# A change to a kernel

A Trainium2 kernel in raw Bass for eight cores. Each change is traced through the code before it is run; then its result is given, and at the end why.

## The inputs

From the reference program:

~~~python
kernel_name = 'mk_adaln_d1_jaxref_2048_d534ad'
def setup_inputs(seed: int = 0):
    np.random.seed(seed)
    _w = jnp.asarray
    def _L0_attn_setup():
        import jax, jax.numpy as jnp
        import numpy as np
        B, S, DIM = (2, 2048, 2048)
        NUM_HEADS, HEAD_DIM, KV_PER = (16, 128, 1)
        NUM_KV = NUM_HEADS * KV_PER
        QKV_OUT = (NUM_HEADS + 2 * NUM_KV) * HEAD_DIM
        key = jax.random.key(seed)
        k1, k2, k3 = jax.random.split(key, 3)
        x = jax.random.normal(k1, (B, S, DIM), dtype=jnp.float32)
        w_qkv = jax.random.normal(k2, (DIM, QKV_OUT), dtype=jnp.float32) * DIM ** (-0.5)
        w_out = jax.random.normal(k3, (NUM_HEADS * HEAD_DIM, DIM), dtype=jnp.float32) * (NUM_HEADS * HEAD_DIM) ** (-0.5)
        return {'x': x, 'w_qkv': w_qkv, 'w_out': w_out}
    _L0_attn_in = _L0_attn_setup()
    def _L0_ffn_setup():
        import jax, jax.numpy as jnp
        import numpy as np
        BLOCK_SIZE = 128
        TOP_K = 16
        key = jax.random.key(seed)
        ks = jax.random.split(key, 6)
        B, S, D = (4, 2048, 2048)
        I, R, NB = (8192, 128, 64)
        s = lambda k, shape, fan_in: jax.random.normal(k, shape, jnp.float32) * (1.0 / np.sqrt(fan_in))
        return {'x': jax.random.normal(ks[0], (B, S, D), jnp.float32), 'gate_w': s(ks[1], (I, D), D), 'up_w': s(ks[2], (I, D), D), 'down_w': s(ks[3], (D, I), I), 'router_w1': s(ks[4], (R, D), D), 'router_w2': s(ks[5], (NB, R), R)}
    _L0_ffn_in = _L0_ffn_setup()
    _L0_c = _w((lambda *s: np.random.randn(*s).astype(np.float32) * 0.05)(8, 2048))
    _L0_wmod = _w((lambda *s: np.random.randn(*s).astype(np.float32) * 0.05)(2048, 6 * 2048) * (2048 ** -0.5))
    _d = {
        "L0_attn_x": _L0_attn_in["x"],
        "L0_attn_w_qkv": _L0_attn_in["w_qkv"],
        "L0_attn_w_out": _L0_attn_in["w_out"],
        "L0_ffn_gate_w": _L0_ffn_in["gate_w"],
        "L0_ffn_up_w": _L0_ffn_in["up_w"],
        "L0_ffn_down_w": _L0_ffn_in["down_w"],
        "L0_ffn_router_w1": _L0_ffn_in["router_w1"],
        "L0_ffn_router_w2": _L0_ffn_in["router_w2"],
        "L0_c": _L0_c,
        "L0_wmod": _L0_wmod,
    }
    _x0 = _d["L0_attn_x"]
    _d["L0_attn_x"] = jax.random.normal(jax.random.fold_in(jax.random.key(seed), 1), (8, 2048, 2048), dtype=_x0.dtype)
    del _x0
    return _d
~~~

## The kernel

This version passes the check below. Parts that the changes do not touch are left out, as marked.

~~~python
import numpy as np
import concourse.bass as bass
import concourse.mybir as mybir
from concourse.bass_utils import run_bass_kernel_spmd
F32 = mybir.dt.float32
BF16 = mybir.dt.bfloat16
AF = mybir.ActivationFunctionType
OP = mybir.AluOpType
AX = mybir.AxisListType.X
S, D, NT, NDC, H, I, NB = 2048, 2048, 16, 16, 16, 8192, 64
EXP_BIAS = -12.0
QK_SCALE = 1.0 / 128.0 ** 0.5
NSLOT = H * 32
GRP = 8
NGRP = NB // GRP
class Chain:
    def __init__(self, e, sem):
        self.e, self.sem, self.n = e, sem, 0
    def step(self, ins):
        ins.then_inc(self.sem, 1)
        self.n += 1
    def last(self):
        if self.n:
            self.e.wait_ge(self.sem, self.n)
LATE = {450: ("q", 15, 0, 4), 454: ("k", 15, 0, 4), 458: ("k", 15, 1, 4), 462: ("k", 15, 2, 4),
        466: ("k", 15, 3, 8), 474: ("q", 15, 1, 8), 482: ("q", 15, 2, 8), 490: ("q", 15, 3, 8)}
class Fills:
# ... lines 28 to 46 left out
    def take(self):
        self.n += 1
        return self.n - 1
    @staticmethod
    def has_tr(s):
        return s % 8 == 2 and s >= 10
    @staticmethod
    def tr_of(s):
        return (s - 10) // 8
    @staticmethod
    def at(s):
        h, r = divmod(s, 32)
        j = r // 2
        if h >= 14:
            return LATE[s][:3] if s in LATE else None
        if j % 2 == 1:
            return "v", h // 2 + 1, (h % 2) * 8 + j // 2
        j //= 2
        return ("q" if j < 4 else "k"), h + 1, j % 4
    @staticmethod
    def work(s):
        if s < 448:
            return Fills.at(s - s % 2) + (8 * (s % 2), 8 * (s % 2) + 8)
        for s0 in LATE:
            kind, a, b, n = LATE[s0]
            if s0 <= s < s0 + n:
                return kind, a, b, (s - s0) * 16 // n, (s - s0 + 1) * 16 // n
        return None
    @staticmethod
    def piece(s):
        k = {0: 0, 2: 1, 3: 2, 4: 3, 6: 4}.get(s % 8)
        return None if k is None or 5 * (s // 8) + k >= 256 else 5 * (s // 8) + k
    def w_last(self, w):
        return (self.q if w % 2 == 0 else self.k)[w // 2, 3]
FILL = Fills()
def ffn_round(r):
    if r < 9:
        return divmod(r, 3)
    if r < 12:
        return r - 9, 3
    G, q = divmod(r, 32)
    if q < 20:
        return divmod(r, 4)
    strip, b = divmod(q - 20, 3)
    return GRP * G + 5 + b, strip
def down_before(r):
    G, q = divmod(r, 32)
    if q >= 26:
        return ((G, q - 26),)
    if G and q in (1, 2):
        return ((G - 1, q + 5),)
    return ()
def first_dcs(step):
    return range((step - 6) * 8 // 5, (step - 5) * 8 // 5) if step >= 6 else ()
BLOCK_END = {}
for _r in range(4 * NB):
    BLOCK_END[ffn_round(_r)[0]] = _r
def build_nc():
    nc = bass.Bass("TRN2", target_bir_lowering=False)
    x_hbm = nc.dram_tensor("x", [S, D], F32, kind="ExternalInput").ap()
    c_h = nc.dram_tensor("c", [1, D], F32, kind="ExternalInput").ap()
    wmp_h = nc.dram_tensor("wmod_first", [2 * D, D], F32, kind="ExternalInput").ap()
    wmod_h = nc.dram_tensor("wmod", [4 * D, D], F32, kind="ExternalInput").ap()
    wqk_h = nc.dram_tensor("wqk", [H * 2 * 128, D], F32, kind="ExternalInput").ap()
    wv_h = nc.dram_tensor("wv", [8 * 128, 2 * D], F32, kind="ExternalInput").ap()
    wout_h = nc.dram_tensor("w_out", [4 * 128, 8192], F32, kind="ExternalInput").ap()
    wgu_h = nc.dram_tensor("wgu", [I, 2 * D], F32, kind="ExternalInput").ap()
    wd_h = nc.dram_tensor("wd", [I, D], F32, kind="ExternalInput").ap()
    r1_h = nc.dram_tensor("r1T", [128, D], F32, kind="ExternalInput").ap()
    r2_h = nc.dram_tensor("r2T", [128, NB], F32, kind="ExternalInput").ap()
    y_hbm = nc.dram_tensor("y", [S, D], F32, kind="ExternalOutput").ap()
    acc_h = nc.dram_tensor("acc", [S, D], F32, kind="Internal").ap()
    vec_h = nc.dram_tensor("vec", [2, D], F32, kind="Internal").ap()
    maskT_h = nc.dram_tensor("maskT", [NB, S], BF16, kind="Internal").ap()
    def alloc(name, shape, dt):
        return nc.alloc_sbuf_tensor(name, shape, dt).ap()
    g_rows = alloc("g_rows", [32, 128], F32)
    ident = alloc("ident", [128, 128], BF16)
    identf = alloc("identf", [128, 128], F32)
    r2T = alloc("r2T_sb", [128, NB], F32)
    modv = alloc("modv", [128, 96], F32)
# ... lines 128 to 139 left out
    m8 = alloc("m8", [128, 8], F32)
    R1 = alloc("R1", [128, 32768], BF16)
    R2 = alloc("R2", [128, 32768], BF16)
    M = alloc("M", [128, 37952], BF16)
    PS = nc.alloc_psum_tensor("PS", [128, 4096], F32).ap()
    def bank(i):
        return PS[:, 512 * i:512 * (i + 1)]
    def bankb(i):
        return bank(i).bitcast(BF16)
    def mb(byte, n):
        return M[:, byte // 2:byte // 2 + n]
    def mf(byte, n):
        return M[:, byte // 2:byte // 2 + 2 * n].bitcast(F32)
    hT = R1.rearrange("p (s c t) -> p s c t", s=4, c=16)
    combT = R2.rearrange("p (c t) -> p c t", c=16)
    h2T = combT
    x_a = [R2[:, 4096 * j:4096 * (j + 1)].bitcast(F32) for j in range(8)]
    x_a += [R1[:, 24576 + 4096 * j:28672 + 4096 * j].bitcast(F32) for j in range(2)]
    x_a += [mf(59520, 2048), mf(67712, 2048)]
    pt = [mb(2048 * j, 1024) for j in range(2)]
# ... lines 160 to 163 left out
    wqk = [mb(39040 + 4096 * j, 2048).rearrange("p (c j) -> p c j", c=16) for j in range(3)]
    wv = [mb(51328 + 8192 * j, 4096).rearrange("p (c j) -> p c j", c=16) for j in range(2)]
    wm = [mb(67712 + 1024 * j, 512) for j in range(4)]
    silu_rep = mb(71808, 2048)
    wm_p = [mb(4096 + 4096 * j, 2048).rearrange("p (c j) -> p c j", c=16) for j in range(8)]
    c_rep = x_a[4]
    c_rows = parts[0:32, 0:128]
    xs = [mf(b, 2048) for b in (51328, 59520, 4096, 20480, 12288)]
    ga_rep = mf(39040, 2048)
    lo = [mb(47232 + 1024 * j, 512) for j in range(4)]
    f32b = [mf(2048 * j, 512) for j in range(2)]
    r1f = xs[1]
    r1hi = mb(67712, 2048).rearrange("p (c j) -> p c j", c=16)
    r1lo = mb(71808, 2048).rearrange("p (c j) -> p c j", c=16)
    rr = mf(32832, 512)
    lg = mf(34880, 256)
    lz = mf(35904, 64)
    lz2 = mf(36160, 64)
    mask_tm = mb(36416, 256)
    mask_fm = mb(36928, 512)[0:64, :]
    wo = [R1[:, 8192 * j:8192 * (j + 1)].rearrange("p (c j) -> p c j", c=16) for j in range(4)]
    gu = [R1[:, 4096 * j:4096 * (j + 1)].rearrange("p (a c j) -> p a c j", a=2, c=16) for j in range(3)]
    hid = R1[:, 16384:32768].rearrange("p (b t) -> p b t", b=GRP)
    mrep = [mb(39040 + 1024 * j, 512) for j in range(8)]
    sil = [mb(28736 + 1024 * j, 512) for j in range(2)]
    um = [mb(30784 + 1024 * j, 512) for j in range(2)]
    wd = [mb(b + 4096 * j, 2048) for b in (4096, 51328) for j in range(4)]
    ys = [mf(20480, 2048), R1[:, 12288:16384].bitcast(F32), mf(67712, 2048)]
    gb_rep = [mf(0, 1024), mf(47232, 1024)]
    def sem(name):
        return nc.alloc_semaphore(name)
    s_gi, s_mk4 = sem("gp_init"), sem("mask_part")
    s_con, s_one, s_c, s_cc, s_r2 = sem("con"), sem("ones"), sem("c_in"), sem("c_col_in"), sem("r2_in")
    s_dv = sem("dve_step")
    s_silu, s_ct = sem("silu_c"), sem("c_tr")
    s_wmp = [sem(f"wmp_in{j}") for j in range(8)]
    s_wm = [sem(f"wm_in{j}") for j in range(4)]
    s_mod, s_ca1, s_stt = sem("mod"), sem("ca1"), sem("mod_piece")
    s_xa = [sem(f"x_in{j}") for j in range(12)]
    s_var, s_rt, s_ln, s_xh = sem("ln_var"), sem("ln_root"), sem("ln_stat"), sem("xhat")
    s_t, s_ta, s_td = sem("x_tr"), sem("x_ev_act"), sem("x_ev_dve")
    s_wqk = [sem(f"wqk_in{j}") for j in range(3)]
    s_wv = [sem(f"wv_in{j}") for j in range(2)]
    s_u, s_ue = sem("fill_mm"), sem("fill_ev")
    s_s, s_exp, s_pv, s_cst = sem("s_mm"), sem("exp"), sem("pv_mm"), sem("norm")
    s_gc, s_vec, s_ga, s_gb = sem("gate_cols"), sem("vec_out"), sem("ga_in"), sem("gb_in")
    s_cb1 = sem("cb1")
    s_wo = [sem(f"wo_in{j}") for j in range(4)]
    s_r1, s_r1s = sem("r1_in"), sem("r1_split")
    s_op, s_x1 = sem("op_mm"), sem("x1")
    s_xs = [sem(f"xs_in{j}") for j in range(5)]
    s_xo = [sem(f"x1_out{j}") for j in range(5)]
    s_var2, s_rt2, s_ln2, s_xh2 = sem("ln2_var"), sem("ln2_root"), sem("ln2_stat"), sem("xhat2")
    s_t2, s_f, s_hi, s_lo = sem("h2_tr"), sem("h2_f32"), sem("h2_hi"), sem("h2_lo")
    s_z, s_rr, s_lg, s_mk = sem("rz_mm"), sem("rr"), sem("lg_mm"), sem("mask")
    s_mt, s_mf, s_mo = sem("mask_tr"), sem("mask_fm"), sem("mask_out")
    s_mr = [sem(f"mrep_in{j}") for j in range(8)]
    s_gu = [sem(f"gu_in{j}") for j in range(3)]
    s_wd = [sem(f"wd_in{j}") for j in range(8)]
    s_g, s_up, s_si, s_um, s_hid = sem("g_mm"), sem("u_mm"), sem("silu"), sem("um"), sem("hid")
    s_dn, s_y, s_yl = sem("dn_mm"), sem("y_add"), sem("y_last")
    s_yi = [sem(f"y_in{j}") for j in range(3)]
    s_yo = [sem(f"y_out{j}") for j in range(3)]
    def pe_fill(e, u, kind, a, b, first, last):
        dst = bank(6 + u % 2)
        if first == 0:
            if u >= 2:
                e.wait_ge(s_ue, u - 1)
            if kind == "v":
                e.wait_ge(s_wv[a % 2], 16 * (a // 2 + 1))
            else:
                w = 2 * a + (kind == "k")
                e.wait_ge(s_wqk[w % 3], 16 * (w // 3 + 1))
        for dc in range(first, last):
            if kind == "v":
                mm = e.matmul(dst[:, 0:256], hT[:, b // 4, dc, (b % 4) * 128:(b % 4) * 128 + 128], wv[a % 2][:, dc, :],
                              start=(dc == 0), stop=(dc == 15))
            else:
                w = 2 * a + (kind == "k")
                mm = e.matmul(dst, wqk[w % 3][:, dc, :], hT[:, b, dc, :],
                              start=(dc == 0), stop=(dc == 15))
        if last == 16:
            mm.then_inc(s_u, 1)
    def pe_gate_tr(e):
        u = FILL.gate
        e.wait_ge(s_ue, u - 1)
        e.wait_ge(s_gc, 2)
        e.matmul(bank(6 + u % 2)[0:32, 0:128], gcol, identf, start=True, stop=True, is_transpose=True
                 ).then_inc(s_u, 1)
    def pe_head_tr(e, qi):
        u = FILL.tr[qi]
        e.wait_ge(s_ue, u - 1)
        e.wait_ge(s_cst, qi + 1)
        for st in range(4):
            mm = e.matmul(bankb(6 + u % 2)[:, st * 128:(st + 1) * 128],
                          cst[qi % 2][:, st * 128:(st + 1) * 128], ident,
                          start=(st == 0), stop=(st == 3), is_transpose=True)
        mm.then_inc(s_u, 1)
    def pe_x_tr(e, t, strip, dc):
        bk = t % 4 if t >= 48 else t % 2
        if t in (50, 51):
            e.wait_ge(s_ue, 4)
        elif t >= 2:
            back = t - 4 if t >= 52 else t - 2
            e.wait_ge(s_ta if t % 2 == 0 else s_td, back // 2 + 1)
        for k in range(4):
            i = 4 * strip + k
            if dc == 0:
                e.wait_ge(s_xh, i + 1)
            mm = e.matmul(bank(bk)[:, k * 128:(k + 1) * 128], x_a[i % 12][:, dc * 128:(dc + 1) * 128],
                          identf, start=(k == 0), stop=(k == 3), is_transpose=True)
        mm.then_inc(s_t, 1)
    def pe_mod(e, dc):
        if dc >= 2:
            e.wait_ge(s_ca1, dc - 1)
        for half in range(2):
            m = 2 * dc + half
            e.wait_ge(s_wmp[m % 8], 16 * (m // 8 + 1))
            for kc in range(16):
                mm = e.matmul(bank(6 + dc % 2)[:, half:half + 1], wm_p[m % 8][:, kc, :], silu_col[:, kc:kc + 1],
                              start=(half == 0 and kc == 0), stop=(kc == 15), skip_group_check=True)
        mm.then_inc(s_mod, 1)
    def pe_first_fills(e, dc):
        if dc == 0:
            e.wait_ge(s_wv[0], 16)
            e.wait_ge(s_wqk[0], 16)
            e.wait_ge(s_wqk[1], 16)
        e.wait_ge(s_ta if dc % 2 == 0 else s_td, 3 * dc // 2 + 1)
        for k in range(4):
            mm = e.matmul(bank(2 + k // 2)[:, (k % 2) * 256:(k % 2) * 256 + 256],
                          hT[:, 0, dc, k * 128:(k + 1) * 128], wv[0][:, dc, :],
                          start=(dc == 0 and k % 2 == 0), stop=(dc == 15), skip_group_check=True)
            if dc == 15:
                mm.then_inc(s_u, 1)
        for k in range(2):
            mm = e.matmul(bank(4 + k), wqk[k][:, dc, :], hT[:, 0, dc, :], start=(dc == 0), stop=(dc == 15))
            if dc == 15:
                mm.then_inc(s_u, 1)
    def pe_scores(e, s):
        h, r = divmod(s, 32)
        q, g = divmod(r, 8)
        if s >= 2:
            e.wait_ge(s_exp, s - 1)
        if g == 0:
            e.wait_ge(s_ue, FILL.q[h, q] + 1)
        if q == 0 and g % 2 == 0:
            e.wait_ge(s_ue, FILL.k[h, g // 2] + 1)
        for k in range(2):
            t = 2 * g + k
            mm = e.matmul(bank(2 * (s % 2) + k), kT[h % 2][:, t * 128:(t + 1) * 128],
                          qT[h % 2][:, q * 512:(q + 1) * 512], start=True, stop=True)
        mm.then_inc(s_s, 1)
    def pe_values(e, s):
        h, r = divmod(s, 32)
        q, g = divmod(r, 8)
# ... lines 319 to 363 left out
    def pe_logits(e, s):
        e.wait_ge(s_rr, s + 1)
        if s == 0:
            e.wait_ge(s_r2, 16)
            e.wait_ge(s_ue, FILL.n)
        else:
            e.wait_ge(s_mk, s)
        for tt in range(4):
            mm = e.matmul(bank(7)[:, tt * 64:(tt + 1) * 64], rr[:, tt * 128:(tt + 1) * 128], r2T,
                          start=True, stop=True, skip_group_check=True)
        mm.then_inc(s_lg, 1)
    def pe_mask_tr(e, s):
        e.wait_ge(s_mk, s + 1)
        for tt in range(4):
            mm = e.matmul(bankb(6)[0:64, tt * 128:(tt + 1) * 128], mask_tm[:, tt * 64:(tt + 1) * 64], ident,
                          start=(tt == 0), stop=(tt == 3), is_transpose=True)
        mm.then_inc(s_mt, 1)
    def pe_down(e, G, half):
        if G == 0 and half == 0:
            e.wait_ge(s_mf, 4)
        e.wait_ge(s_hid, 32 * G + 23 + 3 * (half // 2))
        for i in range(2 * half, 2 * half + 2):
            for n in range(4):
                k = G * 64 + 4 * i + n
                if k >= 4:
                    e.wait_ge(s_y, k - 3)
                for b in range(GRP):
                    if i == 0 and n == 0:
                        e.wait_ge(s_wd[b], 16 * (G + 1))
                    mm = e.matmul(bank(4 + k % 4), hid[:, b, i * 128:(i + 1) * 128],
                                  wd[b][:, n * 512:(n + 1) * 512], start=(b == 0), stop=(b == GRP - 1))
                mm.then_inc(s_dn, 1)
    def pe(e):
        e.wait_ge(s_con, 4)
        e.wait_ge(s_cc, 32)
        e.matmul(bank(0)[:, 0:32], c_rows, identf[0:32, 0:32], start=True, stop=True, is_transpose=True
                 ).then_inc(s_ct, 1)
        e.wait_ge(s_silu, 1)
        for step in range(NDC):
            pe_mod(e, step)
            for dc in first_dcs(step):
                for strip in range(3):
                    pe_x_tr(e, 3 * dc + strip, strip, dc)
                if dc:
                    pe_first_fills(e, dc - 1)
        pe_first_fills(e, 15)
        e.wait_ge(s_ca1, 16)
        u = 6
        for strip in range(1, 4):
            if strip == 3:
                for dc in range(NDC):
                    pe_x_tr(e, 48 + dc, 3, dc)
            e.wait_ge(s_ta, 32 if strip == 3 else 24)
            e.wait_ge(s_td, 32 if strip == 3 else 24)
            for k in range(4):
                pe_fill(e, u + k, "v", 0, 4 * strip + k, 0, 16)
            pe_fill(e, u + 4, "q", 0, strip, 0, 16)
            pe_fill(e, u + 5, "k", 0, strip, 0, 16)
            u += 6
        e.wait_ge(s_ue, 24)
        e.wait_ge(s_one, 2)
        pe_scores(e, 0)
        for s in range(NSLOT):
            if s + 1 < NSLOT:
                pe_scores(e, s + 1)
            if FILL.has_tr(s):
                pe_head_tr(e, FILL.tr_of(s))
            if s == 448:
                pe_gate_tr(e)
            f = FILL.work(s)
            if f:
                kind, a, b, first, last = f
# ... lines 436 to 438 left out
        for i in range(NT):
            for n in range(4):
# ... lines 441 to 454 left out
                if i >= 4:
# ... lines 456 to 461 left out
                    if i % 4 == 1 and n == 3:
                        pe_mask_tr(e, s)
        for G in range(NGRP):
            for r in range(32 * G, 32 * G + 32):
                for d in down_before(r):
# ... lines 467 to 470 left out
                else:
                    e.wait_ge(s_si, r - 1)
                e.wait_ge(s_gu[b % 3], 16 * (b // 3 + 1))
                e.wait_ge(s_hi, 16 * (strip + 1))
                for dc in range(16):
# ... lines 476 to 483 left out
                for dc in range(16):
                    mm = e.matmul(bank(2 * (r % 2) + 1), gu[b % 3][:, 1, dc, :],
                                  h2T[:, dc, strip * 512:(strip + 1) * 512],
                                  start=(dc == 0), stop=(dc == 15))
                mm.then_inc(s_up, 1)
                if 1 <= r <= 4:
                    for dc in range(4 * r - 4, 4 * r):
# ... lines 491 to 493 left out
                if r == 6:
                    pe_mask_tr(e, 3)
        pe_down(e, NGRP - 1, 6)
        pe_down(e, NGRP - 1, 7)
    def act_root(e, i, var, root):
        o = 8 * (i % 2)
        e.wait_ge(var, i + 1)
        e.activation(lnt[:, o + 1:o + 2], lnt[:, o:o + 1], AF.Sqrt).then_inc(root, 1)
    def act_xhat(e, i):
        if i in (0, 12):
            act_root(e, i, s_var, s_rt)
        if i not in (11, 15):
            act_root(e, i + 1, s_var, s_rt)
        e.wait_ge(s_ln, i + 1)
        e.activation(x_a[i % 12], x_a[i % 12], AF.Identity, scale=rstd[:, i:i + 1], bias=nmr[:, i:i + 1]
                     ).then_inc(s_xh, 1)
    def act_x_ev(e, t, strip, dc):
        e.wait_ge(s_t, t + 1)
        e.wait_ge(s_ca1, dc + 1)
        e.activation(hT[:, strip, dc, :], bank(t % 4 if t >= 48 else t % 2), AF.Identity,
                     scale=ca1[:, dc:dc + 1], bias=modv[:, dc:dc + 1]).then_inc(s_ta, 1)
    def act_fill_ev(e, strip, j):
        u = 6 * strip + j
        e.wait_ge(s_u, u + 1 if strip else (2, 2, 4, 4, 5, 6)[j])
        if strip:
            src = bank(6 + u % 2)
        else:
            src = bank((2, 2, 3, 3, 4, 5)[j])[:, 256 * (j % 2) if j < 4 else 0:]
        if j < 4:
            e.activation(vv[0][:, 4 * strip + j, :, 0:128], src[:, 0:256].rearrange("p (a c) -> p a c", a=2),
                         AF.Copy).then_inc(s_ue, 1)
        else:
            dst = (qT if j == 4 else kT)[0]
            e.activation(dst[:, strip * 512:(strip + 1) * 512], src, AF.Copy).then_inc(s_ue, 1)
    def act_xhat2(e, i):
        e.wait_ge(s_ln2, i + 1)
        e.wait_ge(s_xo[i % 5], 16 * (i // 5 + 1))
        e.activation(xs[i % 5], xs[i % 5], AF.Identity, scale=rstd[:, i:i + 1], bias=nmr[:, i:i + 1]
                     ).then_inc(s_xh2, 1)
    def act_hi(e, s, dc):
        t = 16 * s + dc
        e.wait_ge(s_t2, t + 1)
        if t >= 2:
            e.wait_ge(s_lo, t - 1)
        else:
            e.wait_ge(s_cb1, 1)
        e.activation(f32b[t % 2], bank(4 + t % 2), AF.Identity, scale=cb1[:, dc:dc + 1],
                     bias=modv[:, 48 + dc:49 + dc]).then_inc(s_f, 1)
        e.activation(h2T[:, dc, s * 512:(s + 1) * 512], bank(4 + t % 2), AF.Identity,
                     scale=cb1[:, dc:dc + 1], bias=modv[:, 48 + dc:49 + dc]).then_inc(s_hi, 1)
    def act_rr(e, s):
        e.wait_ge(s_z, 16 * (s + 1))
        if s:
            e.wait_ge(s_lg, s)
        e.activation(rr, bank(6), AF.Silu).then_inc(s_rr, 1)
    def act(e):
        e.wait_ge(s_ct, 1)
        e.activation(silu_col, bank(0)[:, 0:16], AF.Silu).then_inc(s_silu, 1)
        for i in range(12):
            act_xhat(e, i)
        for t in range(0, 48, 2):
            act_x_ev(e, t, t % 3, t // 3)
        for j in range(6):
            act_fill_ev(e, 0, j)
        for j in range(4):
            act_fill_ev(e, 1, j)
        act_xhat(e, 12)
        act_fill_ev(e, 1, 4)
        act_xhat(e, 13)
        act_fill_ev(e, 1, 5)
        act_fill_ev(e, 2, 0)
        act_fill_ev(e, 2, 1)
        act_xhat(e, 14)
        act_fill_ev(e, 2, 2)
        act_fill_ev(e, 2, 3)
        act_xhat(e, 15)
        act_fill_ev(e, 2, 4)
        act_fill_ev(e, 2, 5)
        for dc in range(0, 16, 2):
            act_x_ev(e, 48 + dc, 3, dc)
        for j in range(6):
            act_fill_ev(e, 3, j)
        e.wait_ge(s_c, 16)
        e.activation(silu_rep, c_rep, AF.Silu).then_inc(s_silu, 1)
        for s in range(NSLOT):
            e.wait_ge(s_s, s + 1)
            if s >= 2:
                e.wait_ge(s_pv, s - 1)
            else:
                e.wait_ge(s_con, 5)
            e.activation(pt[s % 2], PS[:, 1024 * (s % 2):1024 * (s % 2) + 1024], AF.Exp,
                         bias=gtmp[:, 31:32], scale=QK_SCALE).then_inc(s_exp, 1)
        for i in range(NT):
            if i >= 4 and i % 4 == 0:
                for dc in range(16):
                    act_hi(e, i // 4 - 1, dc)
            act_root(e, i, s_var2, s_rt2)
            if i >= 4 and i % 4 == 0:
                act_rr(e, i // 4 - 1)
            act_xhat2(e, i)
        for r in range(4 * NB):
            if 2 <= r <= 5:
                for dc in range(4 * r - 8, 4 * r - 4):
                    act_hi(e, 3, dc)
            if r == 5:
                act_rr(e, 3)
            e.wait_ge(s_g, r + 1)
            if r >= 2:
                e.wait_ge(s_hid, r - 1)
            e.activation(sil[r % 2], bank(2 * (r % 2)), AF.Silu).then_inc(s_si, 1)
    def dve_var(e, c, i, done):
        c.last()
        c.step(e.bn_aggr(mv[:, 2 * i:2 * i + 2], bnst))
        c.last()
        o = 8 * (i % 2)
        e.tensor_scalar(lnt[:, o:o + 1], mv[:, 2 * i + 1:2 * i + 2], 1e-5, None, OP.add).then_inc(done, 1)
    def dve_rstd(e, c, i, var, root, done):
        ve, sd, r0, a, b = (lnt[:, 8 * (i % 2) + j:8 * (i % 2) + j + 1] for j in range(5))
        e.wait_ge(root, i + 1)
        c.step(e.reciprocal(r0, sd))
        c.last()
        e.wait_ge(var, i + 1)
        c.step(e.scalar_tensor_tensor(a, r0, r0, ve, OP.mult, OP.mult))
        c.last()
        c.step(e.tensor_scalar(b, a, -0.5, 1.5, OP.mult, OP.add))
        c.last()
        c.step(e.tensor_mul(rstd[:, i:i + 1], r0, b))
        c.last()
        e.scalar_tensor_tensor(nmr[:, i:i + 1], mv[:, 2 * i:2 * i + 1], -1.0, rstd[:, i:i + 1],
                               OP.mult, OP.mult).then_inc(done, 1)
    def dve_stat(e, c, i):
        xt = x_a[i % 12]
        e.wait_ge(s_xa[i % 12], 16 * (i // 12 + 1))
        if i:
            e.wait_ge(s_var, i)
        if i >= 2:
            e.wait_ge(s_ln, i - 1)
        for q in range(4):
            c.step(e.bn_stats(bnst[:, 6 * q:6 * q + 6], xt[:, 512 * q:512 * (q + 1)]))
        dve_var(e, c, i, s_var)
    def dve_x_ev(e, t, strip, dc):
        e.wait_ge(s_t, t + 1)
        e.wait_ge(s_ca1, dc + 1)
        e.tensor_scalar(hT[:, strip, dc, :], bank(t % 4 if t >= 48 else t % 2), ca1[:, dc:dc + 1],
                        modv[:, dc:dc + 1], OP.mult, OP.add).then_inc(s_td, 1)
    def dve_fill_ev(e, u, kind, a, b):
        e.wait_ge(s_u, u + 1)
        src = bank(6 + u % 2)
        if kind == "v":
            e.tensor_copy(vv[a % 2][:, b, :, 0:128], src[:, 0:256].rearrange("p (a c) -> p a c", a=2)
                          ).then_inc(s_ue, 1)
        else:
            dst = (qT if kind == "q" else kT)[a % 2]
            e.tensor_copy(dst[:, b * 512:(b + 1) * 512], src).then_inc(s_ue, 1)
    def dve_head_ev(e, qi):
        u = FILL.tr[qi]
        h, q = divmod(qi, 4)
        e.wait_ge(s_u, u + 1)
        e.tensor_copy(combT[:, h, q * 512:(q + 1) * 512], bankb(6 + u % 2)[:, 0:512]).then_inc(s_ue, 1)
    def dve_norm(e, c, qi):
        acc = PS[:, 2048:3072].rearrange("p (b r) -> p b r", b=2)[:, :, 0:258] \
            .rearrange("p b (a j) -> p b a j", a=2)
        iv = inv4[:, 4 * (qi % 2):4 * (qi % 2) + 4].rearrange("p (b a j) -> p b a j", b=2, a=2)
        e.wait_ge(s_pv, 8 * qi + 8)
        if qi >= 2:
            e.wait_ge(s_u, FILL.tr[qi - 2] + 1)
        c.step(e.reciprocal(iv, acc[:, :, :, 128:129]))
        c.last()
        e.tensor_tensor(cst[qi % 2].rearrange("p (b a j) -> p b a j", b=2, a=2), acc[:, :, :, 0:128],
                        iv.to_broadcast([128, 2, 2, 128]), OP.mult).then_inc(s_cst, 1)
    def dve_gates(e, c, g):
        src = modv[:, 32 + 48 * g:48 + 48 * g]
        ta, tb = gtmp[:, 0:16], gcol[:, 16 * g:16 * g + 16]
        c.last()
        c.step(e.tensor_scalar(ta, src, 0.0, 2.0, OP.is_ge, OP.mult))
        c.step(e.scalar_tensor_tensor(tb, src, -1.0, src, OP.mult, OP.max))
        c.last()
        c.step(e.tensor_scalar(ta, ta, -1.0, None, OP.add))
        c.last()
        e.scalar_tensor_tensor(tb, tb, 0.25, ta, OP.max, OP.mult).then_inc(s_gc, 1)
# ... lines 674 to 688 left out
    def dve_ln2(e, c, i):
        dve_var(e, c, i, s_var2)
        dve_rstd(e, c, i, s_var2, s_rt2, s_ln2)
    def dve_lo(e, s, dc):
        t = 16 * s + dc
        e.wait_ge(s_f, t + 1)
        e.wait_ge(s_hi, t + 1)
        if t >= 4:
            e.wait_ge(s_z, t - 3)
        e.tensor_sub(lo[t % 4], f32b[t % 2], h2T[:, dc, s * 512:(s + 1) * 512]).then_inc(s_lo, 1)
# ... lines 699 to 716 left out
            c.step(e.match_replace(out=lz2, in_to_replace=m8, in_values=lz, imm_value=-1e30))
            c.last()
            e.tensor_tensor(mask_tm[:, tt * 64:(tt + 1) * 64], lgt, lz2, OP.not_equal
                            ).then_inc(s_mk4 if tt < 3 else s_mk, 1)
    def dve_mask_fm(e, s):
        e.wait_ge(s_mt, s + 1)
        if s:
            e.wait_ge(s_mo, 16 * s)
        e.tensor_copy(mask_fm, bankb(6)[0:64, 0:512]).then_inc(s_mf, 1)
    def dve_round(e, r):
        e.wait_ge(s_up, r + 1)
        e.wait_ge(s_mr[r % 8], 16 * (r // 8 + 1))
        b, strip = ffn_round(r)
        if r >= 2:
            e.wait_ge(s_hid, r - 1)
        e.tensor_mul(um[r % 2], bank(2 * (r % 2) + 1), mrep[r % 8]).then_inc(s_um, 1)
        e.wait_ge(s_um, r + 1)
        e.wait_ge(s_si, r + 1)
        if r // 32 and r % 32 < 4:
            e.wait_ge(s_dn, 64 * (r // 32) - 48 + 16 * strip)
        e.tensor_mul(hid[:, b % GRP, strip * 512:(strip + 1) * 512], um[r % 2], sil[r % 2]
                     ).then_inc(s_hid, 1)
    def dve_down(e, c, G, half):
        if G == 0 and half == 0:
            e.wait_ge(s_gb, 32)
        for i in range(2 * half, 2 * half + 2):
            k0 = G * 16 + i
            yt = ys[k0 % 3]
            e.wait_ge(s_yi[k0 % 3], 16 * (k0 // 3 + 1))
            for n in range(4):
                k = 4 * k0 + n
                bk = bank(4 + k % 4)
                e.wait_ge(s_dn, k + 1)
                c.step(e.tensor_mul(bk, bk, gb_rep[n // 2][:, (n % 2) * 512:(n % 2) * 512 + 512]))
                c.last()
                yn = yt[:, n * 512:(n + 1) * 512]
                e.tensor_add(yn, bk, yn).then_inc(s_y, 1)
    def dve(e):
        c = Chain(e, s_dv)
        e.memset(gtmp[:, 31:32], EXP_BIAS).then_inc(s_con, 1)
        for step in range(NDC):
            for i in (2 * step, 2 * step + 1) if step < 6 else ():
                dve_stat(e, c, i)
                if i:
                    dve_rstd(e, c, i - 1, s_var, s_rt, s_ln)
            if step == 5:
                dve_rstd(e, c, 11, s_var, s_rt, s_ln)
            src = bank(6 + step % 2)
            e.wait_ge(s_mod, step + 1)
            c.step(e.tensor_copy(modv[:, step:step + 1], src[:, 0:1]))
            e.tensor_scalar(ca1[:, step:step + 1], src[:, 1:2], 1.0, None, OP.add).then_inc(s_ca1, 1)
            c.last()
            for dc in first_dcs(step):
                for t in range(3 * dc, 3 * dc + 3):
                    if t % 2 == 1:
                        dve_x_ev(e, t, t % 3, dc)
        e.memset(vv[0][:, :, :, 128:129], 1.0).then_inc(s_one, 1)
        e.memset(vv[1][:, :, :, 128:129], 1.0).then_inc(s_one, 1)
        e.wait_ge(s_one, 2)
        for i in range(12, 16):
            dve_stat(e, c, i)
            if i > 12:
                dve_rstd(e, c, i - 1, s_var, s_rt, s_ln)
        dve_rstd(e, c, 15, s_var, s_rt, s_ln)
        for dc in range(1, 16, 2):
            dve_x_ev(e, 48 + dc, 3, dc)
        e.wait_ge(s_silu, 2)
        for s in range(NSLOT):
            if s % 2 == 1:
                f = FILL.work(s)
                if f and f[4] == 16:
                    kind, a, b = f[:3]
                    tile = {"v": FILL.v, "q": FILL.q, "k": FILL.k}[kind][a, b]
                    dve_fill_ev(e, tile, kind, a, b)
            if s == 449:
                e.wait_ge(s_u, FILL.gate + 1)
                e.tensor_copy(g_rows, bank(6 + FILL.gate % 2)[0:32, 0:128]).then_inc(s_ue, 1)
            m = FILL.piece(s)
            if m is not None:
                q = m % 4
                e.wait_ge(s_wm[q], 16 * (m // 4 + 1))
                e.scalar_tensor_tensor(wm[q], wm[q], 1.0, silu_rep[:, q * 512:(q + 1) * 512],
                                       OP.mult, OP.mult, accum_out=parts[:, m:m + 1]).then_inc(s_stt, 1)
# ... lines 800 to 823 left out
        for i in range(NT):
# ... lines 825 to 833 left out
            if i >= 5 and i % 4 == 1:
                dve_mask_fm(e, i // 4 - 1)
        for G in range(NGRP):
            for r in range(32 * G, 32 * G + 32):
                for d in down_before(r):
# ... lines 839 to 844 left out
                if 1 <= r <= 4:
                    for dc in range(4 * r - 4, 4 * r):
                        dve_lo(e, 3, dc)
        dve_down(e, c, NGRP - 1, 6)
        dve_down(e, c, NGRP - 1, 7)
    def sp_x2(e, i):
        if i >= 5:
            e.wait_ge(s_t2, 16 * ((i - 5) // 4 + 1))
        e.dma_start(xs[i % 5], x_hbm[i * 128:(i + 1) * 128, :]).then_inc(s_xs[i % 5], 16)
    def sp_mask(e, r):
        b, strip = ffn_round(r)
        if r >= 8:
            e.wait_ge(s_hid, r - 7)
        e.dma_start(mrep[r % 8], maskT_h[b:b + 1, strip * 512:(strip + 1) * 512].broadcast_to([128, 512])
                    ).then_inc(s_mr[r % 8], 16)
    def sp_y_load(e, k):
        i = k % 16
        if k >= 3:
            e.wait_ge(s_yo[k % 3], 16 * (k // 3))
        if k >= 16:
            e.wait_ge(s_yo[(k - 16) % 3], 16 * ((k - 16) // 3 + 1))
        e.dma_start(ys[k % 3], acc_h[i * 128:(i + 1) * 128, :]).then_inc(s_yi[k % 3], 16)
    def sp_mask_out(e, s):
        e.wait_ge(s_mf, s + 1)
        e.dma_start(maskT_h[:, s * 512:(s + 1) * 512], mask_fm).then_inc(s_mo, 16)
    def sp(e):
        for j in range(2):
            e.dma_start(c_rows[16 * j:16 * j + 16, :], c_h.rearrange("a (k p) -> (a k) p", p=128)
                        ).then_inc(s_cc, 16)
        e.dma_start(r2T, r2_h).then_inc(s_r2, 16)
        for i in range(16):
            if i == 12:
                e.wait_ge(s_t, 46)
            e.dma_start(x_a[i % 12], x_hbm[i * 128:(i + 1) * 128, :]).then_inc(s_xa[i % 12], 16)
        e.wait_ge(s_t, 48)
        e.dma_start(c_rep, c_h.broadcast_to([128, D])).then_inc(s_c, 16)
        e.wait_ge(s_u, FILL.v[7, 15] + 1)
        e.dma_start(r1f, r1_h).then_inc(s_r1, 16)
        sp_x2(e, 0)
        e.wait_ge(s_ue, FILL.gate + 1)
        e.dma_start(vec_h.rearrange("a (k p) -> (a k) p", p=128), g_rows).then_inc(s_vec, 16)
        e.wait_ge(s_pv, 448)
        sp_x2(e, 3)
        e.wait_ge(s_r1s, 8)
        sp_x2(e, 1)
        e.wait_ge(s_s, 480)
        sp_x2(e, 2)
        e.wait_ge(s_u, FILL.q[15, 3] + 1)
        e.wait_ge(s_vec, 16)
        e.dma_start(ga_rep, vec_h[0:1, :].broadcast_to([128, D])).then_inc(s_ga, 16)
        e.wait_ge(s_s, 512)
        sp_x2(e, 4)
        for i in range(NT):
            e.wait_ge(s_x1, 4 * (i + 1))
            e.dma_start(acc_h[i * 128:(i + 1) * 128, :], xs[i % 5]).then_inc(s_xo[i % 5], 16)
            if i >= 4 and i % 4 == 0:
                for j in range(i + 1, min(i + 5, NT)):
                    sp_x2(e, j)
            if i >= 5 and i % 4 == 1:
                sp_mask_out(e, i // 4 - 1)
        e.wait_ge(s_mo, 48)
        for r in range(9):
            sp_mask(e, r)
        e.wait_ge(s_vec, 16)
        e.wait_ge(s_z, 64)
        e.wait_ge(s_lo, 64)
        e.wait_ge(s_hi, 64)
        for hf in range(2):
            e.dma_start(gb_rep[hf], vec_h[1:2, hf * 1024:(hf + 1) * 1024].broadcast_to([128, 1024])
                        ).then_inc(s_gb, 16)
        sp_mask_out(e, 3)
        e.wait_ge(s_mo, 64)
        for j in range(5):
            e.wait_ge(s_xo[j], 16 * ((NT - 1 - j) // 5 + 1))
        e.wait_ge(s_t2, 64)
        e.wait_ge(s_op, 64)
        nmask = 9
        for G in range(NGRP):
            for i in range(NT):
                k = G * 16 + i
                ahead = min(32 * G + 34 + i // 2, 4 * NB)
                while nmask < ahead:
                    sp_mask(e, nmask)
                    nmask += 1
                    if nmask == 12:
                        sp_y_load(e, 0)
                        sp_y_load(e, 1)
                if k == 16 * NGRP - 1:
                    break
                e.wait_ge(s_y, 4 * (k + 1))
                dst = acc_h if G < NGRP - 1 else y_hbm
                e.dma_start(dst[i * 128:(i + 1) * 128, :], ys[k % 3]).then_inc(s_yo[k % 3], 16)
                if k + 2 < 16 * NGRP:
                    sp_y_load(e, k + 2)
        k = 16 * NGRP - 1
        for n in range(4):
            e.wait_ge(s_y, 4 * k + n + 1)
            e.dma_start(y_hbm[15 * 128:, n * 512:(n + 1) * 512], ys[k % 3][:, n * 512:(n + 1) * 512]
                        ).then_inc(s_yl, 16)
        for j in range(3):
            e.wait_ge(s_yo[j], 16 * len([k for k in range(16 * NGRP - 1) if k % 3 == j]))
        e.wait_ge(s_yl, 64)
    def gp_wqk(e, w):
        if w >= 3:
            e.wait_ge(s_u, FILL.w_last(w - 3) + 1)
        e.dma_start(wqk[w % 3].rearrange("p c j -> p (c j)"), wqk_h[w * 128:(w + 1) * 128, :]
                    ).then_inc(s_wqk[w % 3], 16)
    def gp_wv(e, p):
        if p >= 2:
            e.wait_ge(s_u, FILL.v[p - 2, 15] + 1)
        e.dma_start(wv[p % 2].rearrange("p c j -> p (c j)"), wv_h[p * 128:(p + 1) * 128, :]
                    ).then_inc(s_wv[p % 2], 16)
    def gp_wm(e, m):
        if m >= 4:
            e.wait_ge(s_stt, m - 3)
        j, q = divmod(m, 4)
        e.dma_start(wm[m % 4], wmod_h[j * 128:(j + 1) * 128, q * 512:(q + 1) * 512]).then_inc(s_wm[m % 4], 16)
    def gp_gu(e, b):
        if b >= 3:
            e.wait_ge(s_up, BLOCK_END[b - 3] + 1)
        e.dma_start(gu[b % 3].rearrange("p a c j -> p (a c j)"), wgu_h[b * 128:(b + 1) * 128, :]
                    ).then_inc(s_gu[b % 3], 16)
    def gp(e):
        e.memset(ident, 0.0).then_inc(s_gi, 1)
        e.memset(identf, 0.0).then_inc(s_gi, 1)
        e.wait_ge(s_gi, 2)
        e.affine_select(out=ident, in_=ident, compare_op=OP.not_equal, fill=1.0, base=0,
                        pattern=[[-1, 128]], channel_multiplier=1).then_inc(s_con, 2)
        e.affine_select(out=identf, in_=identf, compare_op=OP.not_equal, fill=1.0, base=0,
                        pattern=[[-1, 128]], channel_multiplier=1).then_inc(s_con, 2)
        for m in range(32):
            if m >= 8:
                e.wait_ge(s_mod, (m - 8) // 2 + 1)
            dc, half = divmod(m, 2)
            n = 16 * half + dc
            e.dma_start(wm_p[m % 8].rearrange("p c j -> p (c j)"), wmp_h[n * 128:(n + 1) * 128, :]
                        ).then_inc(s_wmp[m % 8], 16)
            if m == 11:
                gp_wv(e, 0)
                gp_wqk(e, 0)
                gp_wqk(e, 1)
        e.wait_ge(s_xa[1], 32)
        gp_wqk(e, 2)
        e.wait_ge(s_xa[3], 32)
        e.wait_ge(s_t, 48)
        for m in range(4):
            gp_wm(e, m)
        gp_wv(e, 1)
        for s in range(NSLOT):
            if s % 16 == 0 and s // 16 + 3 < 31:
                gp_wqk(e, s // 16 + 3)
            if s == 436:
                gp_wqk(e, 31)
            if s % 64 == 0 and s // 64 + 2 < 8:
                gp_wv(e, s // 64 + 2)
            m = FILL.piece(s)
            if m is not None and m + 4 < 256:
                gp_wm(e, m + 4)
        for n in range(4):
            e.wait_ge(s_u, (FILL.k[15, 0] if n == 0 else FILL.q[15, n]) + 1)
            e.dma_start(wo[n].rearrange("p c j -> p (c j)"), wout_h[n * 128:(n + 1) * 128, :]
                        ).then_inc(s_wo[n], 16)
        e.wait_ge(s_op, 61)
        gp_gu(e, 0)
        e.wait_ge(s_op, 62)
        gp_gu(e, 1)
        gp_gu(e, 2)
        for b in range(NB):
            G, j = divmod(b, GRP)
            if j == 0:
                if G:
                    e.wait_ge(s_dn, 64 * G)
                else:
                    e.wait_ge(s_t2, 64)
            if j < 4:
                for jj in (2 * j, 2 * j + 1):
                    e.dma_start(wd[jj], wd_h[(GRP * G + jj) * 128:(GRP * G + jj + 1) * 128, :]
                                ).then_inc(s_wd[jj], 16)
            if b + 3 < NB:
                gp_gu(e, b + 3)
    with nc.Block() as block:
        @block.tensor
        def _(e):
            pe(e)
        @block.scalar
        def _(e):
            act(e)
        @block.vector
        def _(e):
            dve(e)
        @block.sync
        def _(e):
            sp(e)
        @block.gpsimd
        def _(e):
            gp(e)
    return nc
_CACHE = {}
def _get_nc():
    if "nc" not in _CACHE:
        _CACHE["nc"] = build_nc()
    return _CACHE["nc"]
def kernel(**inputs):
    nc = _get_nc()
    def arr(name):
        return np.asarray(inputs[name], dtype=np.float32)
    x = np.ascontiguousarray(arr("L0_attn_x"))
    c_all = np.ascontiguousarray(arr("L0_c"))
# ... lines 1053 to 1077 left out
    res = run_bass_kernel_spmd(nc, per_core, core_ids=list(range(8)))
    return np.stack([res.results[i]["y"] for i in range(8)], axis=0)
~~~

## The check

Each version is built for the chip and then run in the instruction-level simulator with its race detector on. The run must end, and the outputs must be finite and agree with the reference within bounds. A version can fail by a data race, a semaphore race, a deadlock, NaN or inf, wrong values, a read of memory that it has not written, or a refusal by the build. The simulator fills memory that was never written with NaN and refuses most reads of bytes that still belong to an earlier tile.

## Change 1, to the kernel above

~~~diff
--- before.py
+++ after.py
@@ -96,8 +96,17 @@
     if G and q in (1, 2):
         return ((G - 1, q + 5),)
     return ()
-def first_dcs(step):
-    return range((step - 6) * 8 // 5, (step - 5) * 8 // 5) if step >= 6 else ()
+def turns(step):
+    out = [(0, dc) for dc in (range(3) if step == 2 else (step,) if step > 2 else ())]
+    out += [(1, dc) for dc in (range(3) if step == 4 else (3, 4, 5) if step == 5 else (step,) if step > 5 else ())]
+    out += [(2, dc) for dc in ((2 * step - 12, 2 * step - 11) if 6 <= step < 12 else (step,) if step >= 12 else ())]
+    return out
+def first_fills(step):
+    return (2 * step - 12, 2 * step - 11) if 6 <= step < 11 else (step - 1,) if step >= 11 else ()
+TURN = {}
+for _step in range(NDC):
+    for _sd in turns(_step):
+        TURN[_sd] = len(TURN)
 BLOCK_END = {}
 for _r in range(4 * NB):
     BLOCK_END[ffn_round(_r)[0]] = _r
@@ -188,6 +197,7 @@
     sil = [mb(28736 + 1024 * j, 512) for j in range(2)]
     um = [mb(30784 + 1024 * j, 512) for j in range(2)]
     wd = [mb(b + 4096 * j, 2048) for b in (4096, 51328) for j in range(4)]
+    yx = [R1[:, 4096 * j:4096 * j + 4096].bitcast(F32) for j in (1, 2)]
     ys = [mf(20480, 2048), R1[:, 12288:16384].bitcast(F32), mf(67712, 2048)]
     gb_rep = [mf(0, 1024), mf(47232, 1024)]
     def sem(name):
@@ -224,6 +234,7 @@
     s_dn, s_y, s_yl = sem("dn_mm"), sem("y_add"), sem("y_last")
     s_yi = [sem(f"y_in{j}") for j in range(3)]
     s_yo = [sem(f"y_out{j}") for j in range(3)]
+    s_yx = [sem(f"y_in_last{j}") for j in range(2)]
     def pe_fill(e, u, kind, a, b, first, last):
         dst = bank(6 + u % 2)
         if first == 0:
@@ -288,7 +299,8 @@
             e.wait_ge(s_wv[0], 16)
             e.wait_ge(s_wqk[0], 16)
             e.wait_ge(s_wqk[1], 16)
-        e.wait_ge(s_ta if dc % 2 == 0 else s_td, 3 * dc // 2 + 1)
+        t = TURN[0, dc]
+        e.wait_ge(s_ta if t % 2 == 0 else s_td, t // 2 + 1)
         for k in range(4):
             mm = e.matmul(bank(2 + k // 2)[:, (k % 2) * 256:(k % 2) * 256 + 256],
                           hT[:, 0, dc, k * 128:(k + 1) * 128], wv[0][:, dc, :],
@@ -401,11 +413,10 @@
         e.wait_ge(s_silu, 1)
         for step in range(NDC):
             pe_mod(e, step)
-            for dc in first_dcs(step):
-                for strip in range(3):
-                    pe_x_tr(e, 3 * dc + strip, strip, dc)
-                if dc:
-                    pe_first_fills(e, dc - 1)
+            for strip, dc in turns(step):
+                pe_x_tr(e, TURN[strip, dc], strip, dc)
+            for dc in first_fills(step):
+                pe_first_fills(e, dc)
         pe_first_fills(e, 15)
         e.wait_ge(s_ca1, 16)
         u = 6
@@ -549,25 +560,26 @@
     def act(e):
         e.wait_ge(s_ct, 1)
         e.activation(silu_col, bank(0)[:, 0:16], AF.Silu).then_inc(s_silu, 1)
-        for i in range(12):
-            act_xhat(e, i)
-        for t in range(0, 48, 2):
-            act_x_ev(e, t, t % 3, t // 3)
+        for step in range(NDC):
+            for strip, dc in turns(step):
+                if TURN[strip, dc] % 2 == 0:
+                    act_x_ev(e, TURN[strip, dc], strip, dc)
+            if step < 6:
+                act_xhat(e, 2 * step)
+                act_xhat(e, 2 * step + 1)
         for j in range(6):
             act_fill_ev(e, 0, j)
-        for j in range(4):
+        for j in range(5):
             act_fill_ev(e, 1, j)
         act_xhat(e, 12)
-        act_fill_ev(e, 1, 4)
+        act_fill_ev(e, 1, 5)
         act_xhat(e, 13)
-        act_fill_ev(e, 1, 5)
-        act_fill_ev(e, 2, 0)
-        act_fill_ev(e, 2, 1)
+        for j in range(3):
+            act_fill_ev(e, 2, j)
         act_xhat(e, 14)
-        act_fill_ev(e, 2, 2)
         act_fill_ev(e, 2, 3)
+        act_fill_ev(e, 2, 4)
         act_xhat(e, 15)
-        act_fill_ev(e, 2, 4)
         act_fill_ev(e, 2, 5)
         for dc in range(0, 16, 2):
             act_x_ev(e, 48 + dc, 3, dc)
@@ -741,8 +753,12 @@
             e.wait_ge(s_gb, 32)
         for i in range(2 * half, 2 * half + 2):
             k0 = G * 16 + i
-            yt = ys[k0 % 3]
-            e.wait_ge(s_yi[k0 % 3], 16 * (k0 // 3 + 1))
+            if k0 < 126:
+                yt = ys[k0 % 3]
+                e.wait_ge(s_yi[k0 % 3], 16 * (k0 // 3 + 1))
+            else:
+                yt = yx[k0 - 126]
+                e.wait_ge(s_yx[k0 - 126], 16)
             for n in range(4):
                 k = 4 * k0 + n
                 bk = bank(4 + k % 4)
@@ -759,17 +775,16 @@
                 dve_stat(e, c, i)
                 if i:
                     dve_rstd(e, c, i - 1, s_var, s_rt, s_ln)
-            if step == 5:
-                dve_rstd(e, c, 11, s_var, s_rt, s_ln)
             src = bank(6 + step % 2)
             e.wait_ge(s_mod, step + 1)
             c.step(e.tensor_copy(modv[:, step:step + 1], src[:, 0:1]))
             e.tensor_scalar(ca1[:, step:step + 1], src[:, 1:2], 1.0, None, OP.add).then_inc(s_ca1, 1)
             c.last()
-            for dc in first_dcs(step):
-                for t in range(3 * dc, 3 * dc + 3):
-                    if t % 2 == 1:
-                        dve_x_ev(e, t, t % 3, dc)
+            for strip, dc in turns(step):
+                if TURN[strip, dc] % 2 == 1:
+                    dve_x_ev(e, TURN[strip, dc], strip, dc)
+            if step == 5:
+                dve_rstd(e, c, 11, s_var, s_rt, s_ln)
         e.memset(vv[0][:, :, :, 128:129], 1.0).then_inc(s_one, 1)
         e.memset(vv[1][:, :, :, 128:129], 1.0).then_inc(s_one, 1)
         e.wait_ge(s_one, 2)
@@ -874,7 +889,7 @@
         e.dma_start(r2T, r2_h).then_inc(s_r2, 16)
         for i in range(16):
             if i == 12:
-                e.wait_ge(s_t, 46)
+                e.wait_ge(s_t, TURN[0, 15] + 1)
             e.dma_start(x_a[i % 12], x_hbm[i * 128:(i + 1) * 128, :]).then_inc(s_xa[i % 12], 16)
         e.wait_ge(s_t, 48)
         e.dma_start(c_rep, c_h.broadcast_to([128, D])).then_inc(s_c, 16)
@@ -929,21 +944,27 @@
                     if nmask == 12:
                         sp_y_load(e, 0)
                         sp_y_load(e, 1)
-                if k == 16 * NGRP - 1:
+                if k == 126:
                     break
                 e.wait_ge(s_y, 4 * (k + 1))
                 dst = acc_h if G < NGRP - 1 else y_hbm
                 e.dma_start(dst[i * 128:(i + 1) * 128, :], ys[k % 3]).then_inc(s_yo[k % 3], 16)
-                if k + 2 < 16 * NGRP:
+                if k + 2 < 126:
                     sp_y_load(e, k + 2)
-        k = 16 * NGRP - 1
+                if k == 123:
+                    for j in range(2):
+                        e.wait_ge(s_up, 254 + j)
+                        e.wait_ge(s_yo[(110 + j) % 3], 16 * ((110 + j) // 3 + 1))
+                        e.dma_start(yx[j], acc_h[(14 + j) * 128:(15 + j) * 128, :]).then_inc(s_yx[j], 16)
+        e.wait_ge(s_y, 4 * 127)
+        e.dma_start(y_hbm[14 * 128:15 * 128, :], yx[0]).then_inc(s_yl, 16)
         for n in range(4):
-            e.wait_ge(s_y, 4 * k + n + 1)
-            e.dma_start(y_hbm[15 * 128:, n * 512:(n + 1) * 512], ys[k % 3][:, n * 512:(n + 1) * 512]
+            e.wait_ge(s_y, 4 * 127 + n + 1)
+            e.dma_start(y_hbm[15 * 128:, n * 512:(n + 1) * 512], yx[1][:, n * 512:(n + 1) * 512]
                         ).then_inc(s_yl, 16)
         for j in range(3):
-            e.wait_ge(s_yo[j], 16 * len([k for k in range(16 * NGRP - 1) if k % 3 == j]))
-        e.wait_ge(s_yl, 64)
+            e.wait_ge(s_yo[j], 16 * 42)
+        e.wait_ge(s_yl, 80)
     def gp_wqk(e, w):
         if w >= 3:
             e.wait_ge(s_u, FILL.w_last(w - 3) + 1)
@@ -983,9 +1004,8 @@
                 gp_wv(e, 0)
                 gp_wqk(e, 0)
                 gp_wqk(e, 1)
-        e.wait_ge(s_xa[1], 32)
+        e.wait_ge(s_xa[3], 32)
         gp_wqk(e, 2)
-        e.wait_ge(s_xa[3], 32)
         e.wait_ge(s_t, 48)
         for m in range(4):
             gp_wm(e, m)
@@ -1007,6 +1027,7 @@
         e.wait_ge(s_op, 61)
         gp_gu(e, 0)
         e.wait_ge(s_op, 62)
+        e.wait_ge(s_gu[0], 16)
         gp_gu(e, 1)
         gp_gu(e, 2)
         for b in range(NB):
~~~

### Trace

1. The hunks in order.
 - `first_dcs` gives way to `turns`, `first_fills` and the table `TURN`: numbering of the (strip, dc) transposes for strips 0 to 2.
 - `yx`: two F32 views of R1 at 4096:8192 and 8192:12288. New semaphores `s_yx[0..1]`.
 - `pe_first_fills`: its `s_ta`/`s_td` wait goes through `TURN[0, dc]`.
 - `pe`: step loop over `turns` and `first_fills`; banks 0, 1 and 2 to 5.
 - `act`: xhat and evacuations interleaved by step; later fill evacuations re-spaced.
 - `dve_down`: k0 of 126 and 127 use `yx`.
 - `dve`: `dve_rstd(11)` moves behind the turns of step 5.
 - `sp`: wait `TURN[0, 15] + 1`; tail loads, stores and counts.
 - `gp`: `s_xa[3]` wait before `gp_wqk(e, 2)`; a new `s_gu[0]` wait.

2. `turns` by hand. Step 2: (0,0),(0,1),(0,2) are 0,1,2. Step 3: (0,3)=3. Step 4: (0,4)=4, (1,0..2)=5,6,7. Step 5: (0,5)=8, (1,3..5)=9,10,11. Step 6: (0,6)=12, (1,6)=13, (2,0)=14, (2,1)=15. Steps 7 to 11 add four each, ending at 35 with (2,11). Steps 12 to 15 add three each: (0,15)=45, (1,15)=46, (2,15)=47. The total is 48, each pair once: 24 even and 24 odd, which matches the `24`s waited for before strip 1. `first_fills`: step 6 gives 0,1, step 10 gives 8,9, step 11 gives 10, step 15 gives 14, and 15 follows the loop. All 16 occur in order, so `start=(dc == 0 ...)` and `stop` still frame the groups.

3. Banks 0 and 1. `bk = t % 2`, and `back = t - 2` waits on the evacuator of the same parity: t=2 needs `s_ta` 1, t=7 needs `s_td` 3, t=47 needs `s_td` 23. ACT evacuates even TURNs in order and DVE odd ones, so the counts name the right evacuations. At t=0 bank 0 held the c transpose; PE passed `e.wait_ge(s_silu, 1)` first. At t=48, back=46 needs `s_ta` 24. t=50 and 51 still wait for `s_ue` 4, the readers of banks 2 and 3.

4. Is a first fill able to read hT too early? `hT[:, 0, dc]` is written at TURN[0,dc]. For dc=4, t=4: `s_ta` >= 3, evacuations 0,2,4. For dc=5, t=8: `s_ta` >= 5. For dc=15, t=45: `s_td` >= 23, and 45 is the 23rd odd turn. Exact each time.

5. Operands of the turns. `pe_x_tr` waits for `s_xh` only at dc == 0, and each strip's dc 0 is its first turn (0, 5, 14). `ca1` and `modv` column dc exist by the step's end if dc <= step: step 2 has at most 2, step 6 has (2,1), step 11 has (2,11). Both evacuators also wait `s_ca1` >= dc+1, and DVE produces `ca1[step]` before its turns.

6. Could the interleaving deadlock? `act_xhat(i)` also issues root i+1, except for i of 11 and 15, which needs `s_var` i+2.
 - Act step 1 ends with xhat(3): root 4 needs stat(4), and `s_ln` 4 needs rstd(3). Both are early in DVE step 2 and need no turn. DVE's rstd(4) there needs root 4, which xhat(3) issues before its own `s_ln` wait. PE turn 0 then has `s_xh` 4.
 - Step 4: turn 5 needs `s_xh` 8, from xhat(7) in act step 3. That needs stat(8) and rstd(7), the head of DVE step 4, before the DVE turns.
 - Act step 4 turns 4 and 6 need only PE and `ca1` 5 at most; DVE has issued that before its turns 5 and 7.
 - Step 5: rstd(10) needs root 10 from xhat(9), in act step 4. Turns 8 to 11 follow. rstd(11) needs root 11 from xhat(10), which ACT runs after turns 8 and 10. DVE now runs rstd(11) after turns 9 and 11, so neither holds the other. In its old place it would have waited behind ACT's turns, which wait for `ca1`; the move removes that cycle.
 - Step 6: turn 14 needs `s_xh` 12, xhat(11), with `s_ln` 12 from that rstd.
 - Between steps, `pe_mod(dc)` needs only `s_ca1` dc-1, from DVE step dc-2, and the gp loads need earlier `s_mod`. No loop closes.

7. After step 15. ACT: fills strip 0, strip 1 j 0 to 4, xhat(12), and so on. xhat(12) needs root 13, hence stat(13), which needs `s_ln` 12, already given. The x loads 12 to 15 wait for `s_t` 46: TURN[0,15] is 45, the last read of `x_a[0..3]`. PE's u=17 needs `s_ue` 16, and (2,4), u=16, is evacuated before xhat(15). PE's turns 48 onward need `s_xh` 16, and xhat(15) needs rstd(15) with root 15 from xhat(14). It progresses.

8. Overlays during the earlier evacuations. Strips 0 to 2 of hT are R1 0:24576; `x_a[8]` and `x_a[9]` begin at 24576, the strip 3 area, which is written from turn 48 on, after (2,15). The vv, qT and kT placements are among the left-out lines; their ACT writes still follow `pe_first_fills(15)` through `s_u`, and the DVE memsets still follow `s_mod` 16. `wqk[2]` is M bytes 47232:51328, clear of `x_a[10]` at 59520; waiting for `s_xa[3]` first only delays it.

9. `yx` against gu. `yx[0]` is gu[1] and `yx[1]` is gu[2]. Blocks 61 (slot 1) and 62 (slot 2) are the last there; 63 uses slot 0. In G=7, q=29 is block 61 strip 3, so round 253; q=30 is block 62, round 254. `e.wait_ge(s_up, 254 + j)` gives 254 and 255, meaning rounds 253 and 254 are done, both their g and up matmuls. No gu load follows b=63. `ys[1]` begins at 12288 and hid at 16384: disjoint.

10. DRAM rows 14 and 15. G=6 stored them as k=110 and 111: `s_yo[2]` >= 16*37 and `s_yo[0]` >= 16*38. 110 is the 37th of residue 2 and 111 the 38th of residue 0. Can other increments meet these waits? `sp_y_load` waits for every earlier store of its slot, so by k=123 `s_yo[0]` has been observed at 656 and no ambiguity is left. The Trainium skill's DMA page demands a full count per in-flight transfer; each `s_yx[j]` carries one DMA, and DVE waits for 16.

11. Does SP stall at k=123? It has passed `s_y` 496, which needs half 5, placed by `down_before` before round 255, after PE issued round 254. Thus `s_up` 255 is reachable without SP. All masks were issued at i=0 of G=7, where `ahead` is 256.

12. Tail counts. Loads of `ys` stop at 125 (issued at k=123); stores run 0 to 125, 42 per slot: `16 * 42`. k=126 breaks; row 14 leaves after `s_y` 508, row 15 in quarters at 509 to 512. `s_yl` is 16 + 64 = 80. Every y row is written once.

13. `e.wait_ge(s_gu[0], 16)` in gp: b=0 alone has been issued on it, and its DMA needs nothing later. It closes.

14. Weighing. No fault was found. The riskiest new access is the `yx[1]` load over gu[2], closed by `e.wait_ge(s_up, 254 + j)`; the riskiest ordering is rstd(11), closed by its place after the step 5 turns. Arithmetic is unchanged, so a pass is forecast.

Verdict before the run: it passes the check (chance of passing: 91 in 100).

### Result

The version passed the check.

## Why change 1 passed

A near version deadlocked:

~~~text
DeadlockException: Deadlock detected!
simulate(): machine quiescent with 5 timeline(s) still parked — deadlock:
  Core 0: ACT waits for DVE, DVE waits for ACT.
  Core 0: ACT is stuck at I-28160 (EventSemaphore, just before kernel.py:524): ca1 (Sem123) is 5 and must be >= 6. DVE I-31262 (TensorScalarPtr, kernel.py:783) would add 1, but comes 13 instructions after I-31249, where DVE is stuck; 10 more instructions would add to it.
[cut]
~~~

From that version to this one:

~~~diff
--- before.py
+++ after.py
@@ -776,6 +776,4 @@
                 if i:
                     dve_rstd(e, c, i - 1, s_var, s_rt, s_ln)
-            if step == 5:
-                dve_rstd(e, c, 11, s_var, s_rt, s_ln)
             src = bank(6 + step % 2)
             e.wait_ge(s_mod, step + 1)
@@ -786,4 +784,6 @@
                 if TURN[strip, dc] % 2 == 1:
                     dve_x_ev(e, TURN[strip, dc], strip, dc)
+            if step == 5:
+                dve_rstd(e, c, 11, s_var, s_rt, s_ln)
         e.memset(vv[0][:, :, :, 128:129], 1.0).then_inc(s_one, 1)
         e.memset(vv[1][:, :, :, 128:129], 1.0).then_inc(s_one, 1)
~~~

The riskiest place is the interleaving of ACT and DVE at step 5. In that step ACT first runs its even turns 8 and 10, then `act_xhat(e, 10)`, which also issues `act_root(e, 11, ...)`. Turn 8 is `(0, 5)`, so ACT needs `s_ca1` >= 6, and DVE adds the sixth `ca1` only in its own step 5. `dve_rstd(e, c, 11, ...)` waits for `s_rt` >= 12, which root 11 gives.

The line that keeps this right is the second `if step == 5:` block, placed after the `ca1` write and DVE's turns 9 and 11. By then ACT can pass turns 8 and 10 and reach root 11.

The near version held that block ahead of the `ca1` write. Its message fits: ACT I-28160 waits with `ca1` at 5, needing 6, while DVE I-31262, which would add 1, comes 13 instructions after I-31249, where DVE is stuck. DVE's own wait is cut from the message, but the distance places it: in the near version the `ca1` write is the 13th instruction after `e.wait_ge(root, i + 1)` of `dve_rstd` for i = 11, counting each wait as one.

The deciding rule rests on the PSUM page of the Trainium skill, which calls the ScalarE and VectorE queues strictly first-in, first-out: a wait must not precede an increment that its fulfiller needs.

On a chip. No chip run of this version is shown, and a pass in the simulator leaves that open.

The trace in hindsight. The forecast was right. Step 6 decided it: it named the exact cycle, saying of `rstd(11)` that "In its old place it would have waited behind ACT's turns, which wait for `ca1`". The near version's message confirms this.

In step 7 the witness for u=17 is looser than needed: `s_ue` 16 is already reached by u=15, `(2,3)`, which also precedes `xhat(15)`.

The recounts hold: 48 turns, TURN[0,15] = 45, rounds 253 and 254, 42 stores per slot, `s_yl` 80. The pass settles, for the simulator, the `yx` loads over gu and the tail semaphores. Step 8 rests partly on the left-out vv, qT and kT placements.

To carry over. When two engines' streams are re-interleaved by step, check for each engine that every wait standing before an increment can be met without that increment, here `dve_rstd(11)` on ACT's root against ACT's turns on `ca1`.
